# A change to a kernel

A Trainium2 kernel in raw Bass. Each change is traced through the code before it is run; then its result is given, and at the end why.

## The inputs

From the reference program:

~~~python
kernel_name = 'mk_adj_resnorm_d1_adj_r2_7becdf'
_drawn_inputs = setup_inputs
def setup_inputs(seed: int=0):
    np.random.seed(seed)
    _w = jnp.asarray
    def _rec_inputs():
        import jax
        import jax.numpy as jnp
        _gk = jax.random.key(seed)
        x = -0.0002928 + 1 * jax.random.normal(jax.random.fold_in(_gk, 1), (64, 128, 256), jnp.float32)
        _a = jax.random.bernoulli(jax.random.fold_in(_gk, 2), 0.125, (64, 128, 128))
        _a = jnp.logical_or(_a, jnp.swapaxes(_a, -1, -2))
        _a = jnp.logical_or(_a, jnp.eye(128, dtype=bool))
        adj = _a.astype(jnp.int32)
        return (x, adj)
    x, adj = _rec_inputs()
    def _L0_gnn_setup():
        import jax, jax.numpy as jnp
        import numpy as np
        L = 3
        D = 256
        B, N = (8, 512)
        EPS = 1e-05
        def layernorm(x, gamma, beta):
            mu = jnp.mean(x, axis=-1, keepdims=True)
            var = jnp.var(x, axis=-1, keepdims=True)
            return (x - mu) * jax.lax.rsqrt(var + EPS) * gamma + beta
        key = jax.random.key(seed)
        ks = jax.random.split(key, 12)
        s = 1.0 / np.sqrt(D)
        node_features = jax.random.normal(ks[0], (B, N, D), dtype=jnp.float32)
        adjacency_matrix = jax.random.randint(ks[1], (B, N, N), 0, 2, dtype=jnp.int32)
        return {'node_features': node_features, 'adjacency_matrix': adjacency_matrix, 'attn_w': jax.random.normal(ks[2], (L, 2 * D), dtype=jnp.float32) * (1.0 / np.sqrt(2 * D)), 'attn_b': jax.random.normal(ks[3], (L,), dtype=jnp.float32) * 0.01, 'W1': jax.random.normal(ks[4], (L, D, 4 * D), dtype=jnp.float32) * s, 'b1': jnp.zeros((L, 4 * D), dtype=jnp.float32), 'W2': jax.random.normal(ks[5], (L, 4 * D, D), dtype=jnp.float32) * (1.0 / np.sqrt(4 * D)), 'b2': jnp.zeros((L, D), dtype=jnp.float32), 'g1': jnp.ones((L, D), dtype=jnp.float32), 'beta1': jnp.zeros((L, D), dtype=jnp.float32), 'g2': jnp.ones((L, D), dtype=jnp.float32), 'beta2': jnp.zeros((L, D), dtype=jnp.float32)}
    _L0_gnn_all = _L0_gnn_setup()
    _L0_gnn_in = {k: v for k, v in _L0_gnn_all.items() if k in ('attn_w', 'attn_b', 'W1', 'b1', 'W2', 'b2', 'g1', 'beta1', 'g2', 'beta2')}
    del _L0_gnn_all
    return {'x': x, 'adj': adj, 'L0_gnn_attn_w': _L0_gnn_in['attn_w'], 'L0_gnn_attn_b': _L0_gnn_in['attn_b'], 'L0_gnn_W1': _L0_gnn_in['W1'], 'L0_gnn_b1': _L0_gnn_in['b1'], 'L0_gnn_W2': _L0_gnn_in['W2'], 'L0_gnn_b2': _L0_gnn_in['b2'], 'L0_gnn_g1': _L0_gnn_in['g1'], 'L0_gnn_beta1': _L0_gnn_in['beta1'], 'L0_gnn_g2': _L0_gnn_in['g2'], 'L0_gnn_beta2': _L0_gnn_in['beta2']}
def setup_inputs(seed=0):
    import zlib
    import numpy as np
    out = dict(_drawn_inputs(seed))
    spreads = {'L0_gnn_b1': (0.0, 0.1),
     'L0_gnn_b2': (0.0, 0.1),
     'L0_gnn_g1': (1.0, 0.2),
     'L0_gnn_beta1': (0.0, 0.1),
     'L0_gnn_g2': (1.0, 0.2),
     'L0_gnn_beta2': (0.0, 0.1)}
    factors = {'L0_gnn_attn_b': 64.0}
    for name, (base, spread) in spreads.items():
        noise = np.random.default_rng([zlib.crc32(name.encode()), seed]).standard_normal(out[name].shape)
        drawn = base * np.exp(spread * noise) if base else spread * noise
        out[name] = jnp.asarray(drawn.astype(out[name].dtype))
    for name, factor in factors.items():
        out[name] = (out[name] * factor).astype(out[name].dtype)
    return out
~~~

## The kernel

This version passes the check below. Parts that the changes do not touch are left out, as marked.

~~~python
from contextlib import ExitStack
import concourse.bass as bass
from concourse import mybir
ALU = mybir.AluOpType
ACT = mybir.ActivationFunctionType
F32 = mybir.dt.float32
F32R = mybir.dt.float32r
I32 = mybir.dt.int32
AX_X = mybir.AxisListType.X
P = 128
EPS = 1e-5
MASKED = 1e30
SLOPE = 0.2
def gnn_layers_resnorm_kernel(nc, x, adj, attn_w, attn_b, W1, b1, W2, b2, g1, beta1, g2, beta2, out):
    B, N, D = x.shape
    L, _, F = W1.shape
    G = 4
    NG = B // G
    U = L * NG
    KD = D // P
    KF = F // P
    T = G * N
    GD = G * D
    assert N == P and T == 512 and NG == 16 and KD == 2 and KF == 8
    with ExitStack() as ctx:
        def sb(name, shape, dt=F32):
            return ctx.enter_context(nc.sbuf_tensor(name, shape, dt))
        def psum(name, shape):
            return ctx.enter_context(nc.psum_tensor(name, shape, F32))
        def sem(name):
            return ctx.enter_context(nc.semaphore(name))
        X = sb("X", [P, B * D])
        w1_raw = sb("w1_raw", [P, KD, F])
        w2_raw = sb("w2_raw", [P, KF, D])
        w1_hi = sb("w1_hi", [P, KD, F], F32R)
        w1_lo = sb("w1_lo", [P, KD, F], F32R)
# ... lines 37 to 45 left out
        g1_cols = sb("g1_cols", [P, L, KD])
        beta1_cols = sb("beta1_cols", [P, L, KD])
        b1_cols = sb("b1_cols", [P, L, KF])
        ident = sb("ident", [P, P])
        neg_ident = sb("neg_ident", [P, P])
        neg_ident_r = sb("neg_ident_r", [P, P], F32R)
        minus_half = sb("minus_half", [P, G])
# ... lines 53 to 72 left out
        scratch1 = sb("scratch1", [P, 4, G])
        z1 = sb("z1", [P, GD])
        q = sb("q", [P, GD])
        ht = sb("ht", [P, KD, T])
        ht_hi = sb("ht_hi", [P, KD, T], F32R)
        ht_lo = sb("ht_lo", [P, KD, T], F32R)
        act_out = sb("act_out", [P, 2, T])
        act_hi = sb("act_hi", [P, KF, T], F32R)
        act_lo = sb("act_lo", [P, KF, T], F32R)
        res2 = sb("res2", [P, GD])
        stats2 = sb("stats2", [P, G, 6])
        moments2 = sb("moments2", [P, G, 2])
# ... lines 85 to 87 left out
        moments3 = sb("moments3", [P, G, 2])
        scratch3 = sb("scratch3", [P, 4, G])
        ps_mix = psum("ps_mix", [P, 2, T])
        ps_mlp = psum("ps_mlp", [P, 2, T])
        ps_hid = [psum("ps_hid0", [P, T]), psum("ps_hid1", [P, T])]
        ps_scores = psum("ps_scores", [P, T])
        ps_pt = psum("ps_pt", [P, T])
        params_in = sem("params_in")
        x_in = sem("x_in")
        adj_landed = sem("adj_landed")
        w1_in = sem("w1_in")
# ... lines 99 to 104 left out
        w1_split = sem("w1_split")
        w1_hi_done = sem("w1_hi_done")
        w2_split = sem("w2_split")
        w2_hi_done = sem("w2_hi_done")
        c1_done = sem("c1_done")
        dots_done = sem("dots_done")
        sj_hi_done = sem("sj_hi_done")
        sj_done = sem("sj_done")
        neg_si_done = sem("neg_si_done")
# ... lines 114 to 131 left out
        z1_done = sem("z1_done")
        q_step = sem("q_step")
        zt_mm = sem("zt_mm")
        ht_done = sem("ht_done")
        ht_hi_done = sem("ht_hi_done")
        ht_lo_done = sem("ht_lo_done")
        hid_mm = sem("hid_mm")
        gelu_done = sem("gelu_done")
        act_hi_done = sem("act_hi_done")
        act_lo_done = sem("act_lo_done")
        mlp_mm = sem("mlp_mm")
        res2_done = sem("res2_done")
        stats2_done = sem("stats2_done")
        moments2_done = sem("moments2_done")
        norm2_step = sem("norm2_step")
# ... lines 147 to 151 left out
        moments3_done = sem("moments3_done")
        norm3_step = sem("norm3_step")
        y_done = sem("y_done")
        held = sem("held")
        LAST = (L - 1) * NG
        N_PARAMS = 8 + 2 * KD + L
        def group(u):
            return u % NG
        def layer(u):
            return u // NG
        def xg(u):
            return X[:, bass.ds(group(u) * GD, GD)]
# ... lines 164 to 169 left out
        def col(params, u, c):
            return params[:, bass.ds(layer(u), 1), c]
        def by_graph(ap):
            return ap.rearrange("p (b d) -> p b d", b=G)
        def need(eng, semaphore, value):
            if not isinstance(value, int) or value > 0:
                eng.wait_ge(semaphore, value)
        def hold(eng, semaphore, value):
            need(eng, semaphore, value)
            if not isinstance(value, int):
                eng.sem_inc(held, 1)
        def run_steps(eng, start, step, swap_weights=None, enter_layer=None):
            start()
            step(0, close=None)
            with eng.Fori(0, L - 1) as l:
                if enter_layer is not None:
                    enter_layer(l + 1)
                with eng.Fori(1, NG) as g:
                    step(l * NG + g, close="x")
                if swap_weights is not None:
                    swap_weights(l + 1)
                step(l * NG + NG, close="x")
            with eng.Fori(LAST + 1, U - 3) as t:
                step(t, close="y")
            step(U - 3, close="y", dots=False)
            step(U - 2, close="y", dots=False, scores=False)
            step(U - 1, close="y", dots=False, scores=False, mix=False)
            step(U, close="y", dots=False, scores=False, mix=False, mlp=False)
        ctx.enter_context(nc.allow_non_contiguous_dma(reason="3072 small parameters go down the partitions, once"))
        block = ctx.enter_context(nc.Block())
        @block.sync
        def _(sp):
            def param(dst, src):
                sp.dma_start(dst, src).then_inc(params_in, 16)
            def rows_of(src):
                return src.rearrange("(o l) d -> o l d", o=1).broadcast_to([P, L, src.shape[1]])
            def load_x(g):
                sp.dma_start(by_graph(X[:, bass.ds(g * GD, GD)]),
                             x[bass.ds(g * G, G), :, :].rearrange("b i d -> i b d")).then_inc(x_in, 16)
            def load_adj(u):
                need(sp, blocked_done, u)
                sp.dma_start(by_graph(adj_in[:, :]),
                             adj[bass.ds(group(u) * G, G), :, :].rearrange("b i j -> i b j")
                             ).then_inc(adj_landed, 16)
                hold(sp, adj_landed, 16 * u + 16)
            def load_weights(l):
                need(sp, w1_split, l)
                sp.dma_start(w1_raw[:, :, :], W1[bass.ds(l, 1), :, :].rearrange("o (k p) f -> p (o k) f", p=P)
                             ).then_inc(w1_in, 16)
                need(sp, w2_split, l)
                sp.dma_start(w2_raw[:, :, :], W2[bass.ds(l, 1), :, :].rearrange("o (k p) d -> p (o k) d", p=P)
                             ).then_inc(w2_in, 16)
            def start():
# ... lines 223 to 237 left out
                load_weights(0)
                sp.wait_ge(x_in, 16)
                load_x(1)
                load_adj(1)
                sp.wait_ge(x_in, 32)
                with sp.Fori(2, NG) as g:
                    load_x(g)
                    hold(sp, x_in, 16 * g + 16)
            def step(t, close, dots=True, scores=True, mix=True, mlp=True):
                if close == "y":
                    n = t - 1 - LAST
                    need(sp, stored, 16 * n)
                    sp.dma_start(by_graph(y[:, :]),
                                 x[bass.ds(group(t - 1) * G, G), :, :].rearrange("b i d -> i b d")
                                 ).then_inc(x_first_in, 16)
                if scores:
                    load_adj(t + 2)
                if close == "y":
                    sp.wait_ge(y_done, G * n + G)
                    sp.dma_start(out[bass.ds(group(t - 1) * G, G), :, :].rearrange("b i d -> i b d"),
                                 by_graph(y[:, :])).then_inc(stored, 16)
            run_steps(sp, start, step, enter_layer=load_weights)
            sp.wait_ge(stored, 16 * NG)
        @block.gpsimd
        def _(pool):
            def offsets(u):
                pool.wait_ge(blocked_done, u + 1)
                hold(pool, neg_si_done, u + 1)
                for b in range(G):
                    pool.tensor_scalar(offset[:, b * N:(b + 1) * N], offset[:, b * N:(b + 1) * N], MASKED,
                                       neg_si[:, b:b + 1], ALU.mult, ALU.add).then_inc(offset_done, 1)
            def normalise(n, first, moments_done, moments, scratch, norm_step, src, dst, dst_done):
                var, rstd, nmean, shift = (scratch[:, i, :] for i in range(4))
                pool.wait_ge(moments_done, G * n + G + first)
                hold(pool, dst_done, G * n + first)
                pool.tensor_scalar(var, moments[:, :, 1], EPS, None, ALU.add).then_inc(norm_step, 1)
                pool.tensor_scalar(nmean, moments[:, :, 0], -1.0, None, ALU.mult).then_inc(norm_step, 1)
                pool.wait_ge(norm_step, 4 * n + 2 + first)
                pool.tensor_tensor(rstd, var, minus_half[:, :], ALU.pow).then_inc(norm_step, 1)
                pool.wait_ge(norm_step, 4 * n + 3 + first)
                pool.tensor_tensor(shift, nmean, rstd, ALU.mult).then_inc(norm_step, 1)
                hold(pool, norm_step, 4 * n + 4 + first)
                for b in range(G):
                    pool.tensor_scalar(dst[:, b * D:(b + 1) * D], src[:, b * D:(b + 1) * D], rstd[:, b:b + 1],
                                       shift[:, b:b + 1], ALU.mult, ALU.add).then_inc(dst_done, 1)
            def normalise1(u):
                need(pool, zt_mm, KD * u)
                need(pool, q_step, 2 * u)
                normalise(u, 0, moments1_done, moments1, scratch1, norm1_step, res1, z1, z1_done)
            def residual1(u):
                pool.wait_ge(z1_done, G * u + G)
                pool.wait_ge(c1_done, 1)
                hold(pool, res2_done, 2 * u)
                pool.tensor_tensor(by_graph(q[:, :]), by_graph(z1[:, :]), rows4(g1_rows, u), ALU.mult
                                   ).then_inc(q_step, 1)
                hold(pool, q_step, 2 * u + 1)
                pool.tensor_tensor(by_graph(q[:, :]), by_graph(q[:, :]), rows4(c1_rows, u), ALU.add
                                   ).then_inc(q_step, 1)
# ... lines 296 to 305 left out
            def start():
                for tile in (ident, neg_ident):
                    pool.memset(tile[:, :], 0.0).then_inc(ident_done, 1)
                pool.memset(minus_half[:, :], -0.5).then_inc(norm_const, 1)
                for i, free in enumerate((z2_done, x_scaled, x_done)):
                    pool.memset(res2[:, i:i + 1], 0.0).then_inc(free, 1)
                pool.memset(scratch2[:, 0, 0:1], 0.0).then_inc(norm2_step, 1)
                pool.wait_ge(ident_done, 2)
                for tile, fill in ((ident, 1.0), (neg_ident, -1.0)):
                    pool.affine_select(out=tile[:, :], in_=tile[:, :], compare_op=ALU.not_equal, fill=fill, base=0,
                                       pattern=[[-1, P]], channel_multiplier=1).then_inc(ident_done, 1)
                pool.wait_ge(params_in, 16 * N_PARAMS)
                pool.tensor_tensor(c1_rows[:, :, :], c1_rows[:, :, :], y[:, 0:L * D].rearrange("p (l d) -> p l d", l=L), ALU.add
                                   ).then_inc(c1_done, 1)
                pool.wait_ge(norm_const, 1)
                offsets(0)
                normalise1(0)
                offsets(1)
            def step(t, close, dots=True, scores=True, mix=True, mlp=True):
                if mlp:
                    residual1(t)
                if close:
                    normalise2(t - 1)
                if mix:
                    normalise1(t + 1)
                if scores:
                    offsets(t + 2)
                if close:
                    update_x(t - 1)
                if close == "y":
                    n = t - 1 - LAST
                    normalise(n, 0, moments3_done, moments3, scratch3, norm3_step, y, y, y_done)
            run_steps(pool, start, step)
        @block.scalar
        def _(act):
            def split_weights(l):
                act.wait_ge(w1_in, 16 * l + 16)
                need(act, hid_mm, l * (NG * KF))
                act.activation(w1_hi[:, :, :], w1_raw[:, :, :], ACT.Copy).then_inc(w1_hi_done, 1)
                act.wait_ge(w2_in, 16 * l + 16)
                need(act, mlp_mm, l * (NG * 2))
                act.activation(w2_hi[:, :, :], w2_raw[:, :, :], ACT.Copy).then_inc(w2_hi_done, 1)
            def x_high(u):
                need(act, mix_mm, 2 * u)
                need(act, x_lo_done, u)
                act.activation(x_hi[:, :], xg(u), ACT.Copy).then_inc(x_hi_done, 1)
            def softmax_numerators(u):
                act.wait_ge(neg_max_done, u + 1)
                need(act, pt_mm, u)
                need(act, row_inv_done, u)
                for b in range(G):
                    act.activation(prob[:, b * N:(b + 1) * N], neg_scores[:, b * N:(b + 1) * N], ACT.Exp,
                                   bias=neg_max[:, b:b + 1], scale=-1.0, accum_out=row_sum[:, b:b + 1]
                                   ).then_inc(prob_done, 1)
            def pt_high(u):
                act.wait_ge(pt_mm, u + 1)
                need(act, mix_mm, 2 * u)
                need(act, pt_done, u)
                act.activation(pt_hi[:, :], ps_pt[:, :], ACT.Copy).then_inc(pt_hi_done, 1)
            def h_transposed(u):
                for k in range(KD):
                    act.wait_ge(zt_mm, KD * u + k + 1)
                    if k == 0:
                        need(act, ht_lo_done, u)
                        need(act, hid_mm, KF * u)
                    for dst, done in ((ht, ht_done), (ht_hi, ht_hi_done)):
                        act.activation(dst[:, k, :], ps_mix[:, k, :], ACT.Identity, bias=col(beta1_cols, u, k),
                                       scale=col(g1_cols, u, k)).then_inc(done, 1)
            def gelu(u, c):
                act.wait_ge(hid_mm, KF * u + c + 1)
                need(act, act_lo_done, KF * u + c - 1)
                act.activation(act_out[:, c % 2, :], ps_hid[c % 2][:, :], ACT.Gelu, bias=col(b1_cols, u, c)
                               ).then_inc(gelu_done, 1)
                act.wait_ge(gelu_done, KF * u + c + 1)
                if c == 0:
                    need(act, mlp_mm, 2 * u)
                act.activation(act_hi[:, c, :], act_out[:, c % 2, :], ACT.Copy).then_inc(act_hi_done, 1)
            def start():
                act.wait_ge(x_in, 16)
                x_high(0)
                act.wait_ge(params_in, 16 * N_PARAMS)
                softmax_numerators(0)
                pt_high(0)
                split_weights(0)
                h_transposed(0)
                act.wait_ge(x_in, 32)
                x_high(1)
                softmax_numerators(1)
                pt_high(1)
            def step(t, close, dots=True, scores=True, mix=True, mlp=True):
                if mlp:
                    for c in range(KF):
                        gelu(t, c)
                if scores:
                    x_high(t + 2)
                    softmax_numerators(t + 2)
                if mix:
                    h_transposed(t + 1)
                if scores:
                    pt_high(t + 2)
            run_steps(act, start, step, swap_weights=split_weights)
        @block.vector
        def _(dve):
            def split_weights(l):
                dve.wait_ge(w1_hi_done, l + 1)
                need(dve, hid_mm, l * (NG * KF))
                dve.tensor_tensor(w1_lo[:, :, :], w1_raw[:, :, :], w1_hi[:, :, :].bitcast(F32), ALU.subtract
                                  ).then_inc(w1_split, 1)
                dve.wait_ge(w2_hi_done, l + 1)
                need(dve, mlp_mm, l * (NG * 2))
                dve.tensor_tensor(w2_lo[:, :, :], w2_raw[:, :, :], w2_hi[:, :, :].bitcast(F32), ALU.subtract
                                  ).then_inc(w2_split, 1)
            def token_dots(u):
                dve.wait_ge(x_in, 16 * group(u) + 16)
                need(dve, neg_si_done, u)
                need(dve, sj_done, u)
                for n in range(2 * G):
                    b = n % G
                    sign, weights, dot = (-1.0, wi_rows, si_raw) if n < G else (1.0, wj_rows, sj)
                    need(dve, dots_done, 2 * G * u + n - 1)
                    dve.scalar_tensor_tensor(dot_junk[:, n % 2, :], xb(u, b), sign, row(weights, u), ALU.mult,
                                             ALU.mult, accum_out=dot[:, b:b + 1]).then_inc(dots_done, 1)
                dve.wait_ge(dots_done, 2 * G * u + G)
                need(dve, offset_done, G * u)
                dve.tensor_scalar(neg_si[:, :], si_raw[:, :], bias_attn[:, bass.ds(layer(u), 1)], None, ALU.subtract
                                  ).then_inc(neg_si_done, 1)
                dve.wait_ge(dots_done, 2 * G * u + 2 * G)
                need(dve, scores_mm, u)
                dve.tensor_copy(sj_hi[:, :], sj[:, :]).then_inc(sj_hi_done, 1)
                dve.wait_ge(sj_hi_done, u + 1)
                dve.tensor_tensor(sj_lo[:, :], sj[:, :], sj_hi[:, :].bitcast(F32), ALU.subtract).then_inc(sj_done, 1)
            def compare(u):
                dve.wait_ge(adj_landed, 16 * u + 16)
                need(dve, neg_scores_done, u)
                dve.tensor_tensor(by_graph(offset[:, :]), by_graph(adj_in[:, :]),
                                  neg_ident[:, :].unsqueeze(1).broadcast_to([P, G, N]), ALU.is_le
                                  ).then_inc(blocked_done, 1)
# ... lines 443 to 464 left out
            def add_mix(u):
                dve.wait_ge(row_inv_done, u + 1)
                need(dve, z1_done, G * u)
                for b in range(G):
                    if b % 2 == 0:
                        dve.wait_ge(mix_mm, 2 * u + b // 2 + 1)
                    dve.scalar_tensor_tensor(res1[:, b * D:(b + 1) * D], ps_mix[:, b // 2, (b % 2) * D:(b % 2 + 1) * D],
                                             row_inv[:, b:b + 1], xb(u, b), ALU.mult, ALU.add).then_inc(res1_done, 1)
            def statistics(n, first, src, src_done, per_src, stats, stats_done, moments, moments_done, norm_step):
                need(dve, moments_done, G * n + first)
                for b in range(G):
                    if b % (G // per_src) == 0:
                        dve.wait_ge(src_done, per_src * n + b // (G // per_src) + 1)
                    dve.bn_stats(stats[:, b, :], src[:, b * D:(b + 1) * D]).then_inc(stats_done, 1)
                need(dve, norm_step, 4 * n + first)
                hold(dve, stats_done, G * n + G)
                for b in range(G):
                    dve.bn_aggr(moments[:, b, :], stats[:, b, :]).then_inc(moments_done, 1)
            def statistics1(u):
                statistics(u, 0, res1, res1_done, G, stats1, stats1_done, moments1, moments1_done, norm1_step)
            def h_low(u):
                dve.wait_ge(ht_hi_done, KD * u + KD)
                dve.wait_ge(ht_done, KD * u + KD)
                need(dve, hid_mm, KF * u)
                dve.tensor_tensor(ht_lo[:, :, :], ht[:, :, :], ht_hi[:, :, :].bitcast(F32), ALU.subtract
                                  ).then_inc(ht_lo_done, 1)
            def act_low(u, c):
                dve.wait_ge(act_hi_done, KF * u + c + 1)
                if c == 0:
                    need(dve, mlp_mm, 2 * u)
                dve.tensor_tensor(act_lo[:, c, :], act_out[:, c % 2, :], act_hi[:, c, :].bitcast(F32), ALU.subtract
                                  ).then_inc(act_lo_done, 1)
            def add_mlp(u):
                dve.wait_ge(q_step, 2 * u + 2)
                dve.wait_ge(z2_done, G * u + 1)
                dve.wait_ge(x_scaled, u + 1)
                for i in range(2):
                    dve.wait_ge(mlp_mm, 2 * u + i + 1)
                    dve.tensor_tensor(res2[:, i * T:(i + 1) * T], ps_mlp[:, i, :], q[:, i * T:(i + 1) * T], ALU.add
                                      ).then_inc(res2_done, 1)
            def add_input(u):
                n = u - LAST
                dve.wait_ge(x_done, u + 2)
                dve.wait_ge(x_first_in, 16 * n + 16)
                dve.tensor_tensor(y[:, :], xg(u), y[:, :], ALU.add).then_inc(res3_done, 1)
                statistics(n, 0, y, res3_done, 1, stats3, stats3_done, moments3, moments3_done, norm3_step)
# ... lines 511 to 515 left out
            def start():
                dve.memset(moments2[:, :, :], 0.0).then_inc(moments2_done, 1)
                dve.wait_ge(ident_done, 4)
                dve.tensor_copy(neg_ident_r[:, :], neg_ident[:, :]).then_inc(neg_ident_done, 1)
                dve.wait_ge(params_in, 16 * N_PARAMS)
                token_dots(0)
                compare(0)
                scores_to_mix(0)
                split_weights(0)
                add_mix(0)
                statistics1(0)
                h_low(0)
                token_dots(1)
                compare(1)
                scores_to_mix(1)
                token_dots(2)
            def step(t, close, dots=True, scores=True, mix=True, mlp=True):
                def low(c):
                    if mlp:
                        act_low(t, c)
                if close:
                    add_mlp(t - 1)
                low(0)
                if close:
                    statistics(t - 1, 1, res2, res2_done, 2, stats2, stats2_done, moments2, moments2_done, norm2_step)
                low(1)
                low(2)
                if mix:
                    add_mix(t + 1)
                low(3)
                if mix:
                    statistics1(t + 1)
                low(4)
                if scores:
                    compare(t + 2)
                low(5)
                low(6)
                low(7)
                if scores:
                    masked_scores(t + 2)
                    x_low(t + 2)
                if close == "y":
                    add_input(t - 1)
                if mix:
                    h_low(t + 1)
                if scores:
                    invert_sums(t + 2)
                if dots:
                    token_dots(t + 3)
                if scores:
                    pt_low(t + 2)
            run_steps(dve, start, step, swap_weights=split_weights)
        @block.tensor
        def _(pe):
            def split_product(dst, products, done=None):
                last = None
                for n, (stationary, moving) in enumerate(products):
                    last = pe.matmul(dst, stationary, moving, start=(n == 0), stop=(n == len(products) - 1))
                if done is not None:
                    last.then_inc(done, 1)
            def spread_scores(u):
                pe.wait_ge(sj_done, u + 1)
                need(pe, neg_scores_done, u)
                for b in range(G):
                    split_product(ps_scores[:, b * N:(b + 1) * N],
                                  [(half[:, b:b + 1].broadcast_to([P, N]), neg_ident_r[:, :]) for half in (sj_hi, sj_lo)],
                                  scores_mm if b == G - 1 else None)
            def transpose_probs(u):
                pe.wait_ge(prob_done, G * u + G)
                need(pe, pt_done, u)
                for b in range(G):
                    last = pe.transpose(ps_pt[:, b * N:(b + 1) * N], prob[:, b * N:(b + 1) * N], ident[:, :])
                last.then_inc(pt_mm, 1)
            def mix_neighbours(u):
                pe.wait_ge(pt_done, u + 1)
                pe.wait_ge(x_lo_done, u + 1)
                need(pe, ht_hi_done, KD * u)
                need(pe, ht_done, KD * u)
                for b in range(G):
                    tok, feat = slice(b * N, (b + 1) * N), slice(b * D, (b + 1) * D)
                    split_product(ps_mix[:, b // 2, (b % 2) * D:(b % 2 + 1) * D],
                                  [(pt_hi[:, tok], x_hi[:, feat]), (pt_hi[:, tok], x_lo[:, feat]),
                                   (pt_lo[:, tok], x_hi[:, feat])],
                                  mix_mm if b % 2 else None)
            def transpose_z(u):
                pe.wait_ge(z1_done, G * u + G)
                pe.wait_ge(res1_done, G * u + G)
                for k in range(KD):
                    for b in range(G):
                        last = pe.transpose(ps_mix[:, k, b * N:(b + 1) * N], z1[:, b * D + k * P:b * D + (k + 1) * P],
                                            ident[:, :])
                    last.then_inc(zt_mm, 1)
            def first_product(u, c):
                if c == 0:
                    pe.wait_ge(ht_lo_done, u + 1)
                    pe.wait_ge(w1_split, layer(u) + 1)
                need(pe, gelu_done, KF * u + c - 1)
                cols = slice(c * P, (c + 1) * P)
                split_product(ps_hid[c % 2][:, :],
                              [(w[:, k, cols], h[:, k, :]) for w, h in ((w1_hi, ht_hi), (w1_lo, ht_hi), (w1_hi, ht_lo))
                               for k in range(KD)], hid_mm)
            def second_product(u, b):
                tok = slice(b * N, (b + 1) * N)
                dst = ps_mlp[:, b // 2, (b % 2) * D:(b % 2 + 1) * D]
                if b == 0:
                    pe.wait_ge(w2_split, layer(u) + 1)
                    need(pe, res2_done, 2 * u)
                for c in range(KF):
                    if b == 0:
                        pe.wait_ge(act_hi_done, KF * u + c + 1)
                    pe.matmul(dst, act_hi[:, c, tok], w2_hi[:, c, :], start=(c == 0), stop=False)
                    pe.matmul(dst, act_hi[:, c, tok], w2_lo[:, c, :], start=False, stop=False)
                for c in range(KF):
                    if b == 0:
                        pe.wait_ge(act_lo_done, KF * u + c + 1)
                    last = pe.matmul(dst, act_lo[:, c, tok], w2_hi[:, c, :], start=False, stop=(c == KF - 1))
                if b % 2:
                    last.then_inc(mlp_mm, 1)
            def start():
                pe.wait_ge(ident_done, 4)
                pe.wait_ge(neg_ident_done, 1)
                spread_scores(0)
                transpose_probs(0)
                mix_neighbours(0)
                transpose_z(0)
                spread_scores(1)
                transpose_probs(1)
            def step(t, close, dots=True, scores=True, mix=True, mlp=True):
                if mlp:
                    first_product(t, 0)
                    first_product(t, 1)
# ... lines 647 to 661 left out
                    transpose_probs(t + 2)
                if mlp:
                    second_product(t, 3)
            run_steps(pe, start, step)
_INS = ['x', 'adj', 'L0_gnn_attn_w', 'L0_gnn_attn_b', 'L0_gnn_W1', 'L0_gnn_b1', 'L0_gnn_W2', 'L0_gnn_b2',
        'L0_gnn_g1', 'L0_gnn_beta1', 'L0_gnn_g2', 'L0_gnn_beta2']
_OUTS = [((64, 128, 256), 'float32')]
def kernel(**inputs):
# ... lines 670 to 675 left out
    for name in _INS:
        a = _np.ascontiguousarray(inputs[name])
        arrays[f"in_{name}_dram"] = a
        args.append(nc.dram_tensor(f"in_{name}_dram", a.shape, _mybir.dt.from_np(a.dtype), kind="ExternalInput").ap())
    for i, (shape, dtype) in enumerate(_OUTS):
        dt = _mybir.dt.from_np(_np.dtype(dtype))
        args.append(nc.dram_tensor(f"out_{i}_dram", shape, dt, kind="ExternalOutput").ap())
# ... lines 683 to 687 left out
~~~

## The check

Each version is built for the chip and then run in the instruction-level simulator with its race detector on. The run must end, and the outputs must be finite and agree with the reference within bounds. A version can fail by a data race, a semaphore race, a deadlock, NaN or inf, wrong values, a read of memory that it has not written, or a refusal by the build. The simulator fills memory that was never written with NaN and refuses most reads of bytes that still belong to an earlier tile. The race detector takes semaphore waits and drains, with what follows from them, as order. Queue order serves between TensorE's matmuls and transposes, except in the row-tile case below; on another engine it does not order a compute instruction's write after an earlier compute instruction's read, whatever the distance. It also counts as data races, when nothing orders them, two engines on one PSUM bank and 32-partition quadrant, reads included; two matmuls from different row tiles of one tiling mode into one bank and quadrant; and two Pool instructions in which different Q7 cores both read or both write the same 16 partitions, the cores being counted from each operand's start partition. A wait on an engine's compute instruction covers its earlier compute instructions. Most reads of SBUF or PSUM bytes last written under another tensor's name are refused, padding included.

## Change 1, to the kernel above

~~~diff
--- before.py
+++ after.py
@@ -11,7 +11,7 @@
 EPS = 1e-5
 MASKED = 1e30
 SLOPE = 0.2
-def gnn_layers_resnorm_kernel(nc, x, adj, attn_w, attn_b, W1, b1, W2, b2, g1, beta1, g2, beta2, out):
+def gnn_layers_resnorm_kernel(nc, x, adj, attn_w, attn_b, W1, b1, W2, b2, g1, beta1, g2, beta2, y_dram):
     B, N, D = x.shape
     L, _, F = W1.shape
     G = 4
@@ -46,6 +46,8 @@
         g1_cols = sb("g1_cols", [P, L, KD])
         beta1_cols = sb("beta1_cols", [P, L, KD])
         b1_cols = sb("b1_cols", [P, L, KF])
+        b1_now = sb("b1_now", [P, KF])
+        table_junk = sb("table_junk", [P, 1])
         ident = sb("ident", [P, P])
         neg_ident = sb("neg_ident", [P, P])
         neg_ident_r = sb("neg_ident_r", [P, P], F32R)
@@ -73,10 +75,9 @@
         scratch1 = sb("scratch1", [P, 4, G])
         z1 = sb("z1", [P, GD])
         q = sb("q", [P, GD])
-        ht = sb("ht", [P, KD, T])
-        ht_hi = sb("ht_hi", [P, KD, T], F32R)
-        ht_lo = sb("ht_lo", [P, KD, T], F32R)
-        act_out = sb("act_out", [P, 2, T])
+        zt_hi = sb("zt_hi", [P, KD, T], F32R)
+        zt_lo = sb("zt_lo", [P, KD, T], F32R)
+        act_out = sb("act_out", [P, 4, T])
         act_hi = sb("act_hi", [P, KF, T], F32R)
         act_lo = sb("act_lo", [P, KF, T], F32R)
         res2 = sb("res2", [P, GD])
@@ -107,6 +108,8 @@
         w2_split = sem("w2_split")
         w2_hi_done = sem("w2_hi_done")
         c1_done = sem("c1_done")
+        bias_mm = sem("bias_mm")
+        b1_done = sem("b1_done")
         dots_done = sem("dots_done")
         sj_hi_done = sem("sj_hi_done")
         sj_done = sem("sj_done")
@@ -132,9 +135,8 @@
         z1_done = sem("z1_done")
         q_step = sem("q_step")
         zt_mm = sem("zt_mm")
-        ht_done = sem("ht_done")
-        ht_hi_done = sem("ht_hi_done")
-        ht_lo_done = sem("ht_lo_done")
+        zt_hi_done = sem("zt_hi_done")
+        zt_lo_done = sem("zt_lo_done")
         hid_mm = sem("hid_mm")
         gelu_done = sem("gelu_done")
         act_hi_done = sem("act_hi_done")
@@ -180,21 +182,23 @@
                 eng.sem_inc(held, 1)
         def run_steps(eng, start, step, swap_weights=None, enter_layer=None):
             start()
-            step(0, close=None)
+            step(0, close=False)
             with eng.Fori(0, L - 1) as l:
                 if enter_layer is not None:
                     enter_layer(l + 1)
                 with eng.Fori(1, NG) as g:
-                    step(l * NG + g, close="x")
+                    step(l * NG + g)
                 if swap_weights is not None:
                     swap_weights(l + 1)
-                step(l * NG + NG, close="x")
-            with eng.Fori(LAST + 1, U - 3) as t:
-                step(t, close="y")
-            step(U - 3, close="y", dots=False)
-            step(U - 2, close="y", dots=False, scores=False)
-            step(U - 1, close="y", dots=False, scores=False, mix=False)
-            step(U, close="y", dots=False, scores=False, mix=False, mlp=False)
+                step(l * NG + NG)
+            step(LAST + 1)
+            with eng.Fori(LAST + 2, U - 3) as t:
+                step(t, out=True)
+            step(U - 3, out=True, dots=False)
+            step(U - 2, out=True, dots=False, scores=False)
+            step(U - 1, out=True, dots=False, scores=False, mix=False)
+            step(U, out=True, dots=False, scores=False, mix=False, mlp=False)
+            step(U + 1, out=True, dots=False, scores=False, mix=False, mlp=False, close=False)
         ctx.enter_context(nc.allow_non_contiguous_dma(reason="3072 small parameters go down the partitions, once"))
         block = ctx.enter_context(nc.Block())
         @block.sync
@@ -213,7 +217,8 @@
                              ).then_inc(adj_landed, 16)
                 hold(sp, adj_landed, 16 * u + 16)
             def load_weights(l):
-                need(sp, w1_split, l)
+                need(sp, w1_split, KD * l)
+                need(sp, bias_mm, l)
                 sp.dma_start(w1_raw[:, :, :], W1[bass.ds(l, 1), :, :].rearrange("o (k p) f -> p (o k) f", p=P)
                              ).then_inc(w1_in, 16)
                 need(sp, w2_split, l)
@@ -243,18 +248,18 @@
                 with sp.Fori(2, NG) as g:
                     load_x(g)
                     hold(sp, x_in, 16 * g + 16)
-            def step(t, close, dots=True, scores=True, mix=True, mlp=True):
-                if close == "y":
-                    n = t - 1 - LAST
+            def step(t, dots=True, scores=True, mix=True, mlp=True, close=True, out=False):
+                if out:
+                    n = t - 2 - LAST
                     need(sp, stored, 16 * n)
                     sp.dma_start(by_graph(y[:, :]),
-                                 x[bass.ds(group(t - 1) * G, G), :, :].rearrange("b i d -> i b d")
+                                 x[bass.ds(group(t - 2) * G, G), :, :].rearrange("b i d -> i b d")
                                  ).then_inc(x_first_in, 16)
                 if scores:
                     load_adj(t + 2)
-                if close == "y":
+                if out:
                     sp.wait_ge(y_done, G * n + G)
-                    sp.dma_start(out[bass.ds(group(t - 1) * G, G), :, :].rearrange("b i d -> i b d"),
+                    sp.dma_start(y_dram[bass.ds(group(t - 2) * G, G), :, :].rearrange("b i d -> i b d"),
                                  by_graph(y[:, :])).then_inc(stored, 16)
             run_steps(sp, start, step, enter_layer=load_weights)
             sp.wait_ge(stored, 16 * NG)
@@ -266,7 +271,7 @@
                 for b in range(G):
                     pool.tensor_scalar(offset[:, b * N:(b + 1) * N], offset[:, b * N:(b + 1) * N], MASKED,
                                        neg_si[:, b:b + 1], ALU.mult, ALU.add).then_inc(offset_done, 1)
-            def normalise(n, first, moments_done, moments, scratch, norm_step, src, dst, dst_done):
+            def scale_and_shift(n, first, moments_done, moments, scratch, norm_step, dst_done):
                 var, rstd, nmean, shift = (scratch[:, i, :] for i in range(4))
                 pool.wait_ge(moments_done, G * n + G + first)
                 hold(pool, dst_done, G * n + first)
@@ -276,12 +281,15 @@
                 pool.tensor_tensor(rstd, var, minus_half[:, :], ALU.pow).then_inc(norm_step, 1)
                 pool.wait_ge(norm_step, 4 * n + 3 + first)
                 pool.tensor_tensor(shift, nmean, rstd, ALU.mult).then_inc(norm_step, 1)
+            def normalise(n, first, moments_done, moments, scratch, norm_step, src, dst, dst_done):
+                scale_and_shift(n, first, moments_done, moments, scratch, norm_step, dst_done)
+                rstd, shift = scratch[:, 1, :], scratch[:, 3, :]
                 hold(pool, norm_step, 4 * n + 4 + first)
                 for b in range(G):
                     pool.tensor_scalar(dst[:, b * D:(b + 1) * D], src[:, b * D:(b + 1) * D], rstd[:, b:b + 1],
                                        shift[:, b:b + 1], ALU.mult, ALU.add).then_inc(dst_done, 1)
             def normalise1(u):
-                need(pool, zt_mm, KD * u)
+                need(pool, zt_mm, u)
                 need(pool, q_step, 2 * u)
                 normalise(u, 0, moments1_done, moments1, scratch1, norm1_step, res1, z1, z1_done)
             def residual1(u):
@@ -321,27 +329,27 @@
                 offsets(0)
                 normalise1(0)
                 offsets(1)
-            def step(t, close, dots=True, scores=True, mix=True, mlp=True):
+            def step(t, dots=True, scores=True, mix=True, mlp=True, close=True, out=False):
                 if mlp:
                     residual1(t)
+                if scores:
+                    offsets(t + 2)
+                if out:
+                    scale_and_shift(t - 2 - LAST, 0, moments3_done, moments3, scratch3, norm3_step, y_done)
+                if mix:
+                    normalise1(t + 1)
                 if close:
                     normalise2(t - 1)
-                if mix:
-                    normalise1(t + 1)
-                if scores:
-                    offsets(t + 2)
-                if close:
                     update_x(t - 1)
-                if close == "y":
-                    n = t - 1 - LAST
-                    normalise(n, 0, moments3_done, moments3, scratch3, norm3_step, y, y, y_done)
             run_steps(pool, start, step)
         @block.scalar
         def _(act):
             def split_weights(l):
                 act.wait_ge(w1_in, 16 * l + 16)
                 need(act, hid_mm, l * (NG * KF))
-                act.activation(w1_hi[:, :, :], w1_raw[:, :, :], ACT.Copy).then_inc(w1_hi_done, 1)
+                for k in range(KD):
+                    act.activation(w1_hi[:, k, :], w1_raw[:, k, :], ACT.Copy, scale=g1_cols[:, bass.ds(l, 1), k]
+                                   ).then_inc(w1_hi_done, 1)
                 act.wait_ge(w2_in, 16 * l + 16)
                 need(act, mlp_mm, l * (NG * 2))
                 act.activation(w2_hi[:, :, :], w2_raw[:, :, :], ACT.Copy).then_inc(w2_hi_done, 1)
@@ -362,24 +370,27 @@
                 need(act, mix_mm, 2 * u)
                 need(act, pt_done, u)
                 act.activation(pt_hi[:, :], ps_pt[:, :], ACT.Copy).then_inc(pt_hi_done, 1)
-            def h_transposed(u):
-                for k in range(KD):
-                    act.wait_ge(zt_mm, KD * u + k + 1)
-                    if k == 0:
-                        need(act, ht_lo_done, u)
-                        need(act, hid_mm, KF * u)
-                    for dst, done in ((ht, ht_done), (ht_hi, ht_hi_done)):
-                        act.activation(dst[:, k, :], ps_mix[:, k, :], ACT.Identity, bias=col(beta1_cols, u, k),
-                                       scale=col(g1_cols, u, k)).then_inc(done, 1)
+            def z_high(u):
+                act.wait_ge(zt_mm, u + 1)
+                need(act, hid_mm, KF * u)
+                need(act, zt_lo_done, u)
+                act.activation(zt_hi[:, :, :], ps_mix[:, :, :], ACT.Copy).then_inc(zt_hi_done, 1)
             def gelu(u, c):
                 act.wait_ge(hid_mm, KF * u + c + 1)
-                need(act, act_lo_done, KF * u + c - 1)
-                act.activation(act_out[:, c % 2, :], ps_hid[c % 2][:, :], ACT.Gelu, bias=col(b1_cols, u, c)
-                               ).then_inc(gelu_done, 1)
-                act.wait_ge(gelu_done, KF * u + c + 1)
                 if c == 0:
+                    act.wait_ge(b1_done, layer(u) + 1)
                     need(act, mlp_mm, 2 * u)
-                act.activation(act_hi[:, c, :], act_out[:, c % 2, :], ACT.Copy).then_inc(act_hi_done, 1)
+                need(act, act_lo_done, KF * u + c - 3)
+                for dst, done in ((act_out[:, c % 4, :], gelu_done), (act_hi[:, c, :], act_hi_done)):
+                    act.activation(dst, ps_hid[c % 2][:, :], ACT.Gelu, bias=b1_now[:, c:c + 1]).then_inc(done, 1)
+            def load_table(func):
+                act.activation(table_junk[:, 0:1], ident[:, 0:1], func)
+            def normalise_out(u):
+                n = u - LAST
+                act.wait_ge(norm3_step, 4 * n + 4)
+                for b in range(G):
+                    act.activation(y[:, b * D:(b + 1) * D], y[:, b * D:(b + 1) * D], ACT.Identity,
+                                   bias=scratch3[:, 3, b:b + 1], scale=scratch3[:, 1, b:b + 1]).then_inc(y_done, 1)
             def start():
                 act.wait_ge(x_in, 16)
                 x_high(0)
@@ -387,12 +398,12 @@
                 softmax_numerators(0)
                 pt_high(0)
                 split_weights(0)
-                h_transposed(0)
+                z_high(0)
                 act.wait_ge(x_in, 32)
                 x_high(1)
                 softmax_numerators(1)
                 pt_high(1)
-            def step(t, close, dots=True, scores=True, mix=True, mlp=True):
+            def step(t, dots=True, scores=True, mix=True, mlp=True, close=True, out=False):
                 if mlp:
                     for c in range(KF):
                         gelu(t, c)
@@ -400,21 +411,30 @@
                     x_high(t + 2)
                     softmax_numerators(t + 2)
                 if mix:
-                    h_transposed(t + 1)
+                    z_high(t + 1)
                 if scores:
                     pt_high(t + 2)
+                if out:
+                    normalise_out(t - 2)
+                if mix:
+                    load_table(ACT.Gelu)
             run_steps(act, start, step, swap_weights=split_weights)
         @block.vector
         def _(dve):
             def split_weights(l):
-                dve.wait_ge(w1_hi_done, l + 1)
+                dve.wait_ge(w1_hi_done, KD * l + KD)
                 need(dve, hid_mm, l * (NG * KF))
-                dve.tensor_tensor(w1_lo[:, :, :], w1_raw[:, :, :], w1_hi[:, :, :].bitcast(F32), ALU.subtract
-                                  ).then_inc(w1_split, 1)
+                for k in range(KD):
+                    dve.scalar_tensor_tensor(w1_lo[:, k, :], w1_raw[:, k, :], g1_cols[:, bass.ds(l, 1), k],
+                                             w1_hi[:, k, :].bitcast(F32), ALU.mult, ALU.subtract
+                                             ).then_inc(w1_split, 1)
                 dve.wait_ge(w2_hi_done, l + 1)
                 need(dve, mlp_mm, l * (NG * 2))
                 dve.tensor_tensor(w2_lo[:, :, :], w2_raw[:, :, :], w2_hi[:, :, :].bitcast(F32), ALU.subtract
                                   ).then_inc(w2_split, 1)
+                dve.wait_ge(bias_mm, l + 1)
+                dve.tensor_tensor(b1_now[:, :], ps_hid[0][:, 0:KF], b1_cols[:, bass.ds(l, 1), :].rearrange("p o c -> p (o c)"),
+                                  ALU.add).then_inc(b1_done, 1)
             def token_dots(u):
                 dve.wait_ge(x_in, 16 * group(u) + 16)
                 need(dve, neg_si_done, u)
@@ -482,17 +502,17 @@
                     dve.bn_aggr(moments[:, b, :], stats[:, b, :]).then_inc(moments_done, 1)
             def statistics1(u):
                 statistics(u, 0, res1, res1_done, G, stats1, stats1_done, moments1, moments1_done, norm1_step)
-            def h_low(u):
-                dve.wait_ge(ht_hi_done, KD * u + KD)
-                dve.wait_ge(ht_done, KD * u + KD)
+            def z_low(u):
+                dve.wait_ge(zt_hi_done, u + 1)
                 need(dve, hid_mm, KF * u)
-                dve.tensor_tensor(ht_lo[:, :, :], ht[:, :, :], ht_hi[:, :, :].bitcast(F32), ALU.subtract
-                                  ).then_inc(ht_lo_done, 1)
+                dve.tensor_tensor(zt_lo[:, :, :], ps_mix[:, :, :], zt_hi[:, :, :].bitcast(F32), ALU.subtract
+                                  ).then_inc(zt_lo_done, 1)
             def act_low(u, c):
+                dve.wait_ge(gelu_done, KF * u + c + 1)
                 dve.wait_ge(act_hi_done, KF * u + c + 1)
                 if c == 0:
                     need(dve, mlp_mm, 2 * u)
-                dve.tensor_tensor(act_lo[:, c, :], act_out[:, c % 2, :], act_hi[:, c, :].bitcast(F32), ALU.subtract
+                dve.tensor_tensor(act_lo[:, c, :], act_out[:, c % 4, :], act_hi[:, c, :].bitcast(F32), ALU.subtract
                                   ).then_inc(act_lo_done, 1)
             def add_mlp(u):
                 dve.wait_ge(q_step, 2 * u + 2)
@@ -524,40 +544,37 @@
                 split_weights(0)
                 add_mix(0)
                 statistics1(0)
-                h_low(0)
+                z_low(0)
                 token_dots(1)
                 compare(1)
                 scores_to_mix(1)
                 token_dots(2)
-            def step(t, close, dots=True, scores=True, mix=True, mlp=True):
+            def step(t, dots=True, scores=True, mix=True, mlp=True, close=True, out=False):
                 def low(c):
                     if mlp:
                         act_low(t, c)
                 if close:
                     add_mlp(t - 1)
+                    statistics(t - 1, 1, res2, res2_done, 2, stats2, stats2_done, moments2, moments2_done, norm2_step)
                 low(0)
-                if close:
-                    statistics(t - 1, 1, res2, res2_done, 2, stats2, stats2_done, moments2, moments2_done, norm2_step)
+                if scores:
+                    compare(t + 2)
                 low(1)
-                low(2)
                 if mix:
                     add_mix(t + 1)
+                low(2)
+                if out:
+                    add_input(t - 2)
                 low(3)
                 if mix:
                     statistics1(t + 1)
-                low(4)
-                if scores:
-                    compare(t + 2)
-                low(5)
-                low(6)
-                low(7)
+                for c in range(4, KF):
+                    low(c)
                 if scores:
                     masked_scores(t + 2)
                     x_low(t + 2)
-                if close == "y":
-                    add_input(t - 1)
                 if mix:
-                    h_low(t + 1)
+                    z_low(t + 1)
                 if scores:
                     invert_sums(t + 2)
                 if dots:
@@ -589,8 +606,7 @@
             def mix_neighbours(u):
                 pe.wait_ge(pt_done, u + 1)
                 pe.wait_ge(x_lo_done, u + 1)
-                need(pe, ht_hi_done, KD * u)
-                need(pe, ht_done, KD * u)
+                need(pe, zt_lo_done, u)
                 for b in range(G):
                     tok, feat = slice(b * N, (b + 1) * N), slice(b * D, (b + 1) * D)
                     split_product(ps_mix[:, b // 2, (b % 2) * D:(b % 2 + 1) * D],
@@ -604,16 +620,31 @@
                     for b in range(G):
                         last = pe.transpose(ps_mix[:, k, b * N:(b + 1) * N], z1[:, b * D + k * P:b * D + (k + 1) * P],
                                             ident[:, :])
-                    last.then_inc(zt_mm, 1)
+                last.then_inc(zt_mm, 1)
+            def bias_product(l):
+                pe.wait_ge(w1_in, 16 * l + 16)
+                need(pe, act_hi_done, l * (NG * KF))
+                for c in range(KF):
+                    for k in range(KD):
+                        last = pe.matmul(ps_hid[0][:, c:c + 1], w1_raw[:, k, c * P:(c + 1) * P],
+                                         beta1_cols[:, bass.ds(l, 1), k], start=(k == 0), stop=(k == KD - 1))
+                last.then_inc(bias_mm, 1)
             def first_product(u, c):
+                cols = slice(c * P, (c + 1) * P)
+                dst = ps_hid[c % 2][:, :]
                 if c == 0:
-                    pe.wait_ge(ht_lo_done, u + 1)
-                    pe.wait_ge(w1_split, layer(u) + 1)
-                need(pe, gelu_done, KF * u + c - 1)
-                cols = slice(c * P, (c + 1) * P)
-                split_product(ps_hid[c % 2][:, :],
-                              [(w[:, k, cols], h[:, k, :]) for w, h in ((w1_hi, ht_hi), (w1_lo, ht_hi), (w1_hi, ht_lo))
-                               for k in range(KD)], hid_mm)
+                    pe.wait_ge(w1_split, KD * layer(u) + KD)
+                    pe.wait_ge(zt_hi_done, u + 1)
+                    pe.wait_ge(b1_done, layer(u) + 1)
+                need(pe, act_hi_done, KF * u + c - 1)
+                for n, w in enumerate((w1_hi, w1_lo)):
+                    for k in range(KD):
+                        pe.matmul(dst, w[:, k, cols], zt_hi[:, k, :], start=(n + k == 0), stop=False)
+                if c == 0:
+                    pe.wait_ge(zt_lo_done, u + 1)
+                for k in range(KD):
+                    last = pe.matmul(dst, w1_hi[:, k, cols], zt_lo[:, k, :], start=False, stop=(k == KD - 1))
+                last.then_inc(hid_mm, 1)
             def second_product(u, b):
                 tok = slice(b * N, (b + 1) * N)
                 dst = ps_mlp[:, b // 2, (b % 2) * D:(b % 2 + 1) * D]
@@ -637,10 +668,12 @@
                 spread_scores(0)
                 transpose_probs(0)
                 mix_neighbours(0)
+                pe.wait_ge(params_in, 16 * N_PARAMS)
+                bias_product(0)
                 transpose_z(0)
                 spread_scores(1)
                 transpose_probs(1)
-            def step(t, close, dots=True, scores=True, mix=True, mlp=True):
+            def step(t, dots=True, scores=True, mix=True, mlp=True, close=True, out=False):
                 if mlp:
                     first_product(t, 0)
                     first_product(t, 1)
@@ -662,7 +695,7 @@
                     transpose_probs(t + 2)
                 if mlp:
                     second_product(t, 3)
-            run_steps(pe, start, step)
+            run_steps(pe, start, step, swap_weights=bias_product)
 _INS = ['x', 'adj', 'L0_gnn_attn_w', 'L0_gnn_attn_b', 'L0_gnn_W1', 'L0_gnn_b1', 'L0_gnn_W2', 'L0_gnn_b2',
         'L0_gnn_g1', 'L0_gnn_beta1', 'L0_gnn_g2', 'L0_gnn_beta2']
 _OUTS = [((64, 128, 256), 'float32')]
~~~

### Trace

1. Hunks in order.
 - `out` becomes `y_dram`. `b1_now`, `table_junk` are new; `ht*` become `zt_hi`, `zt_lo`; `act_out` has 4 slots.
 - Semaphores: `bias_mm`, `b1_done`, `zt_hi_done`, `zt_lo_done` are new; `zt_mm` now counts one per u.
 - `run_steps`: output lags by two steps, with a new `step(LAST + 1)` and `step(U + 1)`.
 - SP: `load_weights` waits on `w1_split` KD*l and on `bias_mm`.
 - Pool: `scale_and_shift` is split off, `step` is reordered.
 - ACT: g1 is scaled into `w1_hi`; `z_high`; double Gelu; `load_table`; `normalise_out`.
 - DVE: scaled `w1_lo`, `b1_now`, `z_low`, reordered step.
 - PE: `bias_product` into `ps_hid[0]`, a later wait on `zt_lo_done`.

2. Algebra. The old h = z*g1+beta1 gives W1ᵀh = (g1*W1)ᵀz + W1ᵀbeta1. `w1_raw` row k*P+p matches `g1_cols[:, l, k]`. `w1_lo` = w1_raw*g1 - w1_hi. `b1_now` column c is the product of w1_raw columns c*P..c*P+127 with beta1, plus b1. The hi/lo split is kept with its three products. The values agree.

3. PSUM accumulation in `bias_product`. Eight groups share bank `ps_hid[0]`, each with start at k=0. Does a later start spoil an earlier column? The Trainium skill's PSUM page says the first flag clears bits over the bank, not data; each group ends before the next opens, so columns 0 to c-1 keep their sums. DVE reads one PSUM operand, fp32, which is legal.

4. `bias_product` hazards. PE waits `act_hi_done` at l*128. For l=1 that is 128, all Gelus of layer 0, so ACT no longer reads `ps_hid[0]`. DVE reads after `bias_mm` l+1, and `first_product` c=0 waits `b1_done` layer+1 before overwriting the bank. `b1_now` is overwritten after `bias_mm`, itself after every Gelu that read it. Gelu c=0 waits `b1_done`. `w1_raw` reload for l=1 waits `w1_split` 2 and `bias_mm` 1, so both new readers are covered; ACT's read is covered because DVE waited for `w1_hi_done` 2. beta1_cols is ready: PE waits `params_in` in `start`.

5. Does `start` cycle? DVE `split_weights(0)` waits `bias_mm` 1. PE reaches `bias_product(0)` after `mix_neighbours(0)`, which needs `pt_done` and `x_lo_done` from DVE work ahead of `split_weights(0)`, and w1 from SP. No cycle. At a swap, PE needs only `w1_in` and finished Gelus of the previous step, and DVE has already done every `low(c)` of that step.

6. Gelu pair. Slot c%4 needs `act_low` c-4: count KF*u+c-3, as written; KF=8 keeps slots aligned over u. For u=1, c=0 the wait is 5, covering tile 4 of u=0 (slot 0). `act_hi` reuse waits `mlp_mm` 2u. `first_product` c waits `act_hi_done` KF*u+c-1, i.e. Gelu c-2's second read of the bank, and that wait covers the first one. `act_low` now waits both counts. The removed ACT wait on `gelu_done` ordered the copy's read of `act_out`; the second Gelu reads PSUM instead, so nothing needs it.

7. `ps_mix`. `z_high` waits `zt_mm` u+1, after both banks are transposed. `z_low` waits `zt_hi_done` u+1, so ACT and DVE do not read the banks together. `mix_neighbours` waits `zt_lo_done` u. `zt_hi` and `zt_lo` rewrites wait `hid_mm` KF*u, and ACT also waits `zt_lo_done` u. PE's first four products need `zt_hi_done`, the last two `zt_lo_done`; for c>0 the earlier wait stands. `normalise1` needs `zt_mm` u, the matching new count.

8. Output path, first trip t=34: n=0, u=32. SP loads y; DVE waits `x_done` 34, initial 1 plus updates 0..32, the last issued by Pool in step 33. `bn_aggr` increments `moments3_done`; Pool brings `norm3_step` to 4; ACT waits 4, writes y and gives `y_done` 4; SP stores. At n=1 Pool waits `y_done` 4 before rewriting `scratch3`, and SP waits `stored` 16 before reloading y. Last trip t=49: n=15, `y_done` 64, `stored` 256. Loop coverage 34, 35..44, 45..49 gives n=0..15.

9. Could the reordering deadlock? Step t:
 - DVE `compare(t+2)` follows low(0) and waits for adj. SP issues it after `stored` of the previous trip, which needs ACT's end of step t-1. That in turn needs work up to step t-1 only.
 - DVE `add_mix(t+1)` comes after low(1): ACT may reach c=5 (count 2 suffices), and PE `first_product` up to c=7 needs act_hi of 5. The mix is not starved by Gelu slots. PE's middle lines are left out, so its exact place is not seen.
 - Pool `scale_and_shift` for t-2 needs `add_input(t-2)`, ahead of `statistics1(t+1)` on DVE, the same order as Pool.
 - `normalise2(t-1)` and `update_x(t-1)` now end Pool's step; DVE needs them in step t+1 (`z2_done`, `x_scaled`), or at t+1 for `x_done`. `offsets(t+2)` needs `token_dots(t+2)` from step t-1.
 No cycle appears. The bodies of `normalise2` and `update_x` are unseen.

10. `load_table` writes `table_junk` repeatedly without a semaphore. Is that write-after-write unordered? Between two of them ACT waits `hid_mm` of a product that itself waited on `act_hi_done` of a Gelu issued after the first `load_table`; a wait covers earlier instructions. `ident` was complete before ACT's first `pt_mm` wait, since PE waited `ident_done` 4. The junk is never read.

11. Operands. `ACT.Copy` with a [P,1] scale: the Trainium skill's ScalarE page allows pointer scale; whether the builder treats Copy specially it does not say. Identity with pointer bias and scale was already in use. `w1_hi_done` becomes 2 per layer and DVE waits KD*l+KD. Space: ht's 4 KiB goes, act_out grows 4 KiB, and `b1_now` plus `table_junk` add under 100 bytes. Negligible growth.

12. DVE `b1_now` at l=0 reads `b1_cols` after `params_in`. y's early use as a parameter buffer ends with the `c1_rows` add, before Pool's `offsets(0)`, on which later work depends before SP loads y at step 34.

13. Weighing. No fault was followed to a failure. The riskiest new access is the shared use of `ps_hid[0]` by PE, DVE and ACT around a layer swap, closed by `need(pe, act_hi_done, l * (NG * KF))` and `pe.wait_ge(b1_done, layer(u) + 1)`. Remaining risk lies in the Copy scale operand and the left-out PE step. The forecast is a pass.

Verdict before the run: it passes the check (chance of passing: 85 in 100).

### Result

The version passed the check.

## Why change 1 passed

A near version deadlocked:

~~~text
DeadlockException: Deadlock detected!
simulate(): machine quiescent with 15 timeline(s) still parked — deadlock:
  Core 0: PL waits for DVE, DVE waits for PE, PE waits for PL.
  The program has branches, so an instruction said to be still to come may never run.
  Core 0: PL is stuck at I-268 (TensorScalarPtr, kernel.py:278): moments1_done (Sem137) is 0 and must be >= 4. DVE I-1601 (BNStatsAggregate, kernel.py:502) wou
~~~

From that version to this one:

~~~diff
--- before.py
+++ after.py
@@ -669,8 +669,9 @@
                 transpose_probs(0)
                 mix_neighbours(0)
+                pe.wait_ge(params_in, 16 * N_PARAMS)
+                bias_product(0)
                 transpose_z(0)
                 spread_scores(1)
                 transpose_probs(1)
-                bias_product(0)
             def step(t, dots=True, scores=True, mix=True, mlp=True, close=True, out=False):
                 if mlp:
~~~

The place most likely to break is `start`, where DVE now depends on PE for the layer bias. DVE runs `split_weights(0)` before `add_mix(0)` and `statistics1(0)`, and `split_weights` ends at `dve.wait_ge(bias_mm, l + 1)`. PE must therefore issue `bias_product(0)` before any PE wait that needs those statistics. It does: the call stands after `mix_neighbours(0)` and ahead of `transpose_z(0)`, and its own inputs are `w1_in` and `params_in`, which come from SP alone.

The near version put `bias_product(0)` last in PE's `start`. PE then stopped in `transpose_z(0)` at `pe.wait_ge(z1_done, G * u + G)`. That value comes from Pool's `normalise1(0)`, which waits for `moments1_done` to reach 4. The message shows it at 0, with Pool waiting for DVE, DVE for PE and PE for Pool. The message names neither DVE's nor PE's wait; by the code they are likely `bias_mm` and `z1_done`. The rule comes from the code: each engine's stream waits in order, so a producer placed behind a wait that needs its own consumer never runs.

At a layer swap the same call waits only for `w1_in`, whose load SP issues once the previous layer's `w1_split` and `bias_mm` are in, and for `act_hi_done` of the finished layer, 128 for l = 1, so no such loop forms.

The trace in hindsight. The forecast was right. Step 5 decided it: it found `bias_product(0)` behind `mix_neighbours(0)`, whose DVE inputs precede `split_weights(0)`. It did not spell out the Pool side of the loop, `z1_done` and `moments1_done`. Step 9 rests in part on left-out lines of PE's `step`, `normalise2` and `update_x`. The result settles for the check the doubts over the Copy scale operand, the unsignalled `table_junk` writes and the unseen PE placement; it settles nothing about a chip.

To carry over. When a change makes one engine wait in its start-up code for a new product of another engine, follow the producer's earlier waits back through every engine and check that none needs work the waiting engine issues after that wait.
